# A change to a kernel

A Trainium2 kernel in raw Bass. Each change is traced through the code before it is run; then its result is given, and at the end why.

## The inputs

From the reference program:

~~~python
kernel_name = 'mk_metaformer_d2_conv_nhwc768_r4_4c4161'
~~~

The reference program's inputs, by name, type and shape:

~~~text
x: float32 [8, 16, 16, 192]
L0_conv_qkv_w: float32 [576, 192]
L0_conv_qkv_b: float32 [576]
L0_conv_proj_w: float32 [192, 192]
L0_conv_proj_b: float32 [192]
L0_conv_rel_pos_h: float32 [27, 16]
L0_conv_rel_pos_w: float32 [27, 16]
L0_ffn_in_weight: float32 [768, 192]
L0_ffn_in_bias: float32 [768]
L0_ffn_out_weight: float32 [768, 192]
L1_conv_w1: complex64 [4, 48, 48]
L1_conv_b1: complex64 [4, 48]
L1_conv_w2: complex64 [4, 48, 48]
L1_conv_b2: complex64 [4, 48]
L1_conv_Wb: float32 [192, 192]
L1_conv_bb: float32 [192]
L1_ffn_gate_w: float32 [8, 192]
L1_ffn_w1: float32 [8, 192, 768]
L1_ffn_b1: float32 [8, 768]
L1_ffn_w2: float32 [8, 768, 192]
L1_ffn_b2: float32 [8, 192]
~~~

## The kernel

This version passes the check below. Parts that the changes do not touch are left out, as marked.

~~~python
from contextlib import ExitStack
import concourse.bass as bass
from concourse import mybir
F32 = mybir.dt.float32
BF16 = mybir.dt.bfloat16
I32 = mybir.dt.int32
ALU = mybir.AluOpType
ACT = mybir.ActivationFunctionType
X = mybir.AxisListType.X
ds = bass.ds
P = 128
NIMG = 8
SIDE = 16
TOK = SIDE * SIDE
NTOK = NIMG * TOK
NT = NTOK // P
D = 192
C = 96
WS = 14
WIN = WS * WS
NH = 12
HD = 16
# ... lines 23 to 29 left out
HALF = 64
KROWS = HALF + 48
AUG = 48
HID = 768
HT = HID // P
FREQ = SIDE * (SIDE // 2 + 1)
FT = FREQ // 2
NE = 8
NTILE = 39
CAP = NTOK + P
FREE = NE * CAP
GROUPS = NT // 4
DX = D + 4
XB = 4
W1W = HT * P + HT // 2 * P + HT
BIG = -1.0e30
DOWN, UP = 122144, 181376
MAX_AHEAD = 10
# ... lines 48 to 52 left out
INVERT_AT = 2
TURN_AT = 6
PRODUCT_AT = {3: 0, 4: 1, 6: 2, 8: 3}
def metaformer(nc, a, out):
    with ExitStack() as ctx:
# ... lines 58 to 63 left out
        ps = ctx.enter_context(nc.psum_tensor("ps", [P, 8, 512], F32))
# ... lines 65 to 68 left out
        xs_d = dram("xs_d", (FREE + P, DX))
        x = sb("x", [P, NT, D])
        ident = sb("ident", [P, P])
# ... lines 72 to 111 left out
        def memory(offset, end):
            pos = [offset]
            def place(name, shape, dt=F32):
                t = nc.alloc_sbuf_tensor_at(name, shape, dt, offset=pos[0])
                size = 4
                for n in shape[1:]:
                    size *= n
                pos[0] += -(-size // 32) * 32
                assert pos[0] <= end
                return t
            return place
        w1e = sb("w1e", [P, NE, W1W])
        w2e = sb("w2e", [P, NE, HT, D])
        b2e = sb("b2e", [P, NE, D])
        up = memory(UP, 229376)
# ... lines 127 to 129 left out
        wout = up("wout", [P, HT, D])
        xt = up("xt", [C + 1, 2, 512])
        wb = up("wb", [C + 1, 2, D])
        dft = up("dft", [P, 2, 2 * FREQ])
# ... lines 134 to 138 left out
        down = memory(DOWN, UP)
        xn = down("xn", [P, 4, D])
        xf = down("xf", [C, 2, 2, 2, FREQ])
        y1 = down("y1", [C, 2, 2, 2, FREQ])
# ... lines 143 to 148 stand in the diff
        rev = down("rev", [P, 4, NE])
        step128 = down("step128", [P, NE, 40])
# ... lines 151 to 157 stand in the diff
        rstd4 = down("rstd4", [P, 4])
        g = {n: down("g_" + n, [P, 4, NE]) for n in
             ("logit", "sub", "exp", "prob", "eq", "one1", "one2", "rest", "both", "tot", "cum", "slot", "t")}
        v4 = {n: down("v_" + n, [P, 4]) for n in ("max", "sum", "rsum", "m1", "k1", "m2", "k2", "den", "rden",
                                                  "w1", "w2", "s1", "s2")}
        v8 = {n: down("e_" + n, [P, NE]) for n in ("next", "cnt", "padded", "end")}
        next_i = down("next_i", [P, NE], I32)
        above = down("above", [P, NE, 40])
        ended = down("ended", [P, 40, NE])
# ... lines 167 to 178 stand in the diff
        ys = over_ht("ys", [P, 2, D])
        yb = over_ht("yb", [P, D])
        names = ("spare_ok x_in0 x_in1 x_in2 x_in3 ident_in rel_in w1_in w2_in w3_in "
                 "stat_ok aggr_ok var_ok sd_ok rstd_ok ones_ok zero_ok "
                 "n1 t1 xt1_ok q1_ps k1_ps v1_ps q1_ok k1_ok v1_ok k1_out0 k1_out1 q1_out kp_out "
                 "rel_ps relh_ok relw_ok rel_out0 rel_out1 low_ok k1_low q1_low c_low0 c_low1 "
                 "const_in lb0 lb1 lf0 lf1 v_pair "
                 "m_ps m_red m_turned m_row_ok m_in t_ps t_exp pv o_zero o_tr o_rec o_nrm o_ok o_out o_last0 o_last1 "
# ... lines 187 to 197 stand in the diff
        def keys_stored(eng):
            for k in range(2):
                eng.wait_ge(s[f"k1_out{k}"], 1 + 16 * 4 * (NIMG // 2))
            eng.wait_ge(s["kp_out"], 64)
        def rel_copies(eng, copy, r):
            kind = r % 2
            out_ = rels[:, kind, :].rearrange("p (b t) -> p b t", b=NIMG)
            for j in range(4):
                eng.wait_ge(s["rel_ps"], 4 * r + j + 1)
                bank = ps[0:84, 4 * kind + j, :]
                if kind == 0:
                    rows = bank.rearrange("p (r x) -> p r x", r=4)
                    n = NIMG * WS
                    copy(out_[:, :, 4 * WS * j:4 * WS * (j + 1)].rearrange("p b (r w) -> p r b w", r=4),
                         rows[:, :, 0:n].rearrange("p r (b w) -> p r b w", b=NIMG), "relh_ok")
                    copy(out_[:, :, MAINC + 8 * j:MAINC + 8 * (j + 1)].rearrange("p b (r w) -> p r b w", r=4),
                         rows[:, :, n:P].rearrange("p r (b w) -> p r b w", b=NIMG), "relh_ok")
# ... lines 215 to 229 left out
        def _(sp):
            for name in from_one:
                sp.sem_inc(s[name], 1)
# ... lines 233 to 236 left out
            sp.dma_start(ident[:], a["ident"]).then_inc(s["ident_in"], 16)
# ... lines 238 to 248 left out
            sp.dma_start(xs_d[FREE:, :], a["free_rows"]).then_inc(s["free_in"], 16)
            with sp.Fori(0, NIMG // 2) as it:
                for u in range(2):
                    sp.wait_ge(s["k1_low"], 1 + 2 * it + u + 1)
                    for gq in range(2):
                        sp.dma_start(k_d[0][gq * C:(gq + 1) * C, ds(PAD0 + KBLK * u + it * (2 * KBLK), KBLK)],
                                     kst[:, u, gq, :]).then_inc(s[f"k1_out{u}"], 16)
                        sp.dma_start(k_d[1][gq * C:(gq + 1) * C, ds(PAD0 + KBLK * u + it * (2 * KBLK), KBLK)],
# ... lines 257 to 274 left out
            def load_pair(p, n, low, queries_keys=True, positions=True):
                Q, K = (qb, kb) if low else (qa, ka)
                for e in range(2):
                    r = e * HALF
                    sq = s[("lb" if low else "lf") + str(n)]
                    if queries_keys:
                        sp.dma_start(Q[r:r + HD, n, :], q_d[low][ds(HD * e + 2 * HD * p, HD), :]).then_inc(sq, 16)
                        sp.dma_start(K[r:r + HD, n, :], k_d[low][ds(HD * e + 2 * HD * p, HD), :]).then_inc(sq, 16)
                    if positions:
                        for kind in range(2):
                            sp.dma_start(Q[r + HD + WS * kind:r + HD + WS * (kind + 1), n, :],
                                         rel_d[low][kind][ds(WS * e + 2 * WS * p, WS), :]).then_inc(sq, 16)
# ... lines 287 to 304 left out
            for e in range(2):
                for kind in range(2):
                    first = e * HALF + HD + WS * kind
                    sp.dma_start(qb[first:first + WS, 0, :], lowr[WS * e:WS * e + WS, kind, :]
# ... lines 309 to 321 left out
            def store_outputs(p, to_dram):
                sp.wait_ge(s["o_ok"], 1 + 2 * p + 2)
                for par in range(2):
                    for e in range(2):
# ... lines 326 to 329 left out
                        else:
                            first = HD * e + 2 * HD * p - C
                            dst = ao[first:first + HD, 1, :]
# ... lines 333 to 347 left out
            for k in range(2):
                sp.wait_ge(s["o_ok"], 1 + 2 * (NPAIR - 1) + k + 1)
                for par in range(2):
                    for e in range(2):
                        r = HALF * par + 32 * e
                        rows = slice(C - 2 * HD + HD * e, C - HD + HD * e)
                        dst = ao[rows, 1, 4 * TOK * k:4 * TOK * (k + 1)].rearrange("p (q par t) -> p q par t", q=2, par=2)
                        sp.dma_start(dst[:, :, par, :], ot[r:r + HD, k, :].rearrange("p (q t) -> p q t", q=2)
                                     ).then_inc(s[f"o_last{k}"], 16)
            sp.wait_ge(s["o_out"], 1 + 64 * (NPAIR - 1))
# ... lines 358 to 364 stand in the diff
                sp.dma_start(w2e[:, e, :, :], a["w2e"][:, e, :, :]).then_inc(s["w3_in"], 16)
            sp.dma_start(b2e[:].rearrange("p e d -> p (e d)"), a["b2e"].broadcast_to([P, NE * D])).then_inc(s["w3_in"], 16)
            sp.wait_ge(s["res"], 1 + 3 * NT // 2)
            sp.dma_start(out[0:NT].rearrange("t p d -> p t d"), x[:]).then_inc(s["res_out"], 16)
            sp.dma_start(out[NT], a["free_rows"][:, 0:D]).then_inc(s["res_out"], 16)
            sp.wait_ge(s["g_run"], GROUPS + 1)
            for e in range(NE):
                first = sp.value_load(next_i[0:1, e:e + 1], min_val=0, max_val=FREE - P)
                sp.dma_start(xs_d[ds(first, P), :], a["free_rows"]).then_inc(s["free_in"], 16)
            def first_slot_of(j):
                return sp.value_load(tile_slot[0:1, ds(j, 1)], min_val=0, max_val=FREE)
            def load_rows(j, b, first=None):
                if first is None:
                    first = first_slot_of(j)
                sp.dma_start(xs[:, b, :], xs_d[ds(first, P), :]).then_inc(s[f"xs_in{b}"], 16)
            sp.wait_ge(s["g_tab"], 2)
            firsts = [first_slot_of(j) for j in range(XB)]
            sp.wait_ge(s["free_in"], 16 * (NE + 1))
            sp.wait_ge(s["sc"], 16 * 2 * NT)
            for j in range(XB):
                load_rows(j, j, firsts[j])
            rounds = NTILE // XB - 1
            with sp.Fori(0, rounds) as it:
                for u in range(XB):
                    sp.wait_ge(s["e_ys"], 1 + XB * it + u + 1)
                    load_rows(XB * it + XB + u, u)
            for j in range(XB * (rounds + 1), NTILE):
                sp.wait_ge(s["e_ys"], 1 + j - XB + 1)
                load_rows(j, j % XB)
        @block.gpsimd
        def _(pool):
# ... lines 396 to 412 left out
            def values(p, nbuf):
                for lo, hi, rows in ((0, 2 * NIMG, 98), (2 * NIMG, 3 * NIMG + 1, P)):
                    nc.gpsimd.tensor_copy(
                        vp[0:rows, nbuf, lo:hi, :, 0:HD],
                        v_all[0:rows, lo:hi, ds(p * 32, 32)].rearrange("p k (e d) -> p k e d", e=2)
# ... lines 418 to 441 left out
            nc.gpsimd.dma_start(ab2[:], a["ab2"].broadcast_to([FT, 4 * C])).then_inc(s["w2_in"], 16)
            pool.wait_ge(s["w2_in"], 16 * 13)
            late_op(nc.gpsimd.tensor_scalar(aw1[:, :, 2, :], aw1[:, :, 1, :], -1.0, None, ALU.mult))
            late_op(nc.gpsimd.tensor_scalar(aw2[:, :, 1, 0, :], aw2[:, :, 0, 1, :], -1.0, None, ALU.mult))
            with pool.Fori(0, NPAIR // 2 - 1) as it:
                for nbuf in range(2):
                    pool.wait_ge(s["pv"], 1 + 10 * it + 5 * nbuf + 5)
                    values(2 * it + 2 + nbuf, nbuf)
            for k in range(2):
# ... lines 451 to 476 stand in the diff
                nc.scalar.activation(dst, src, ACT.Copy).then_inc(s[done], 1)
            prepared = [0]
            def prepare(func):
# ... lines 480 to 493 left out
            def queries(i, u, first):
                act.wait_ge(s["q1_ps"], i + 1)
                copy(qt[:, :, ds(first, TOK)], ps[0:C, 2, :].rearrange("p (g t) -> p g t", g=2), "q1_ok")
            turned_image(0, 0)
            deviation(4, NT)
            with act.Fori(0, NIMG // 2 - 1) as it:
# ... lines 500 to 530 left out
            with act.Fori(0, NPAIR // 2 - 1) as it:
# ... lines 532 to 543 left out
            def gelus(it):
                for m in range(HT):
                    act.wait_ge(s["h_ps"], it * (HT // 2) + m // 2 + 1)
                    if m == 0:
                        act.wait_ge(s["f_ps"], 1 + it * 2)
                    nc.scalar.activation(ht[:, m, :], ps[:, 2 + m % 4, :], ACT.Gelu,
                                         bias=win[:, W1W - HT + m:W1W - HT + m + 1]).then_inc(s["h_ok"], 1)
            def spectrum(it, chunks=(0, 1)):
                for k in [2 * c + i for c in chunks for i in range(2)]:
                    act.wait_ge(s["a_x"], 1 + it * 4 + k + 1)
                    copy(xf[:, k // 2, k % 2, :, :].rearrange("p r f -> p (r f)"), ps[0:C, 2 + k, 0:2 * FREQ], "a_xf")
            def rectified(it):
                for k in range(4):
                    act.wait_ge(s["a_p1"], it * 4 + k + 1)
                    nc.scalar.activation(y1[:, k // 2, k % 2, :, :].rearrange("p i f -> p (i f)"),
                                         ps[0:C, 2 + k, 0:2 * FREQ], ACT.Relu,
# ... lines 560 to 570 left out
            def mixing(it):
                spectrum(it, (0,))
                root(it - 1)
                act.wait_ge(s["a_out"], 1 + it * 2)
                turned_tokens(it + GROUPS)
# ... lines 576 to 605 left out
            def gelu(j, u):
                act.wait_ge(s["e_h"], j + 1)
                for m in range(HT):
                    nc.scalar.activation(hts[:, u, m, :], ps[:, 1 + 2 * u + m % 2, m // 2 * P:(m // 2 + 1) * P],
                                         ACT.Gelu, bias=wst[:, u, W1W - HT + m:W1W - HT + m + 1]).then_inc(s["e_g"], 1)
            def turned(j):
                act.wait_ge(s["e_t"], j + 1)
# ... lines 613 to 624 left out
        def _(dve):
            def stats(t):
                nc.vector.bn_stats(stat[:, ds(t, 1), :], x[:, ds(t, 1), :]).then_inc(s["stat_ok"], 1)
# ... lines 628 to 632 left out
            def variances(n, lo, hi, eps):
# ... lines 634 to 638 left out
                nc.vector.tensor_scalar(rstd[:, lo:hi], mv[:, lo:hi, 1], eps, None, ALU.add).then_inc(s["var_ok"], 1)
# ... lines 640 to 661 left out
            def keys_values(i, u, outs, t2):
# ... lines 663 to 672 left out
                nc.vector.tensor_copy(v_all[:, ds(i + 2 * NIMG, 1), :], ps[:, 6:7, 0:D]).then_inc(s["v1_ok"], 1)
# ... lines 674 to 681 left out
            nc.vector.tensor_scalar(kpad[:], ps[0:C, 3, 0:2 * PAD0].rearrange("p (g t) -> p g t", g=2), HD ** -0.5, None,
                                    ALU.mult).then_inc(s["k1_ok"], 1)
# ... lines 684 to 715 left out
            def sums_out(p, k, step):
# ... lines 717 to 723 left out
                elif step == 2:
                    dve.wait_ge(s["o_rec"], done + 1)
                    nc.vector.tensor_tensor(by_block(onr[:])[:, :, 0:HD], by_block(ott[:])[:, :, 0:HD],
                                            rinv[:].unsqueeze(2).broadcast_to([P, 16, HD]), ALU.mult
# ... lines 728 to 733 left out
            def pair(p, n):
                first = p == 0
                for mu in range(MAX_AHEAD, 20):
                    step = mu - MAX_AHEAD - INVERT_AT
                    if 0 <= step < 4 and not first:
                        sums_out(p - 1, 1, step)
                    if p + 1 < NPAIR:
                        maxima(p + 1, 1 - n, mu)
                for mu in range(MAX_AHEAD):
                    if p + 2 < NPAIR:
                        maxima(p + 2, n, mu)
                    step = mu - MAX_AHEAD + 4
                    if step >= 0:
                        sums_out(p, 0, step)
# ... lines 748 to 756 left out
            for step in range(4):
                sums_out(NPAIR - 1, 1, step)
            def carry_wait():
                nc.vector.tensor_copy(carry4[:], ident[0:1, 0:1])
            def onto_residual(t, bank, made, group_tile=None):
                xi = x[:, ds(t, 2), :]
                nc.vector.tensor_tensor(xi, xi, ps[:, bank, 0:2 * D].rearrange("p (k d) -> p k d", k=2), ALU.add
# ... lines 764 to 767 left out
                for k in range(2):
                    if group_tile is None:
                        stats(t + k)
                    else:
                        nc.vector.bn_stats(st4[:, group_tile + k, :], x[:, ds(t + k, 1), :]).then_inc(s["n_stat"], 1)
# ... lines 773 to 791 left out
            with dve.Fori(0, GROUPS - 1) as it:
# ... lines 793 to 797 left out
            dve.wait_ge(s["t4"], 1 + GROUPS)
            normals(0)
            residual("f_ps", NT // 2, GROUPS - 1)
            variances(3, NT - 4, NT, 1e-6)
            inv_std(NT - 4, NT)
            def biases(it):
                for k in range(4):
                    dve.wait_ge(s["a_p2"], it * 4 + k + 1)
                    nc.vector.tensor_tensor(y2[:, k // 2, k % 2, :], ps[0:FT, 2 + k, 0:4 * C], ab2[:], ALU.add
                                            ).then_inc(s["a_y2"], 1)
            tt, red = nc.vector.tensor_tensor, nc.vector.tensor_reduce
# ... lines 809 to 813 left out
            def per8(v):
                return v.unsqueeze(2).broadcast_to([P, 4, NE])
# ... lines 816 to 819 left out
            def mixed(it):
                for k in range(2):
                    dve.wait_ge(s["a_out"], 1 + it * 2 + k + 1)
                    onto_residual(it * 4 + 2 * k, 6 + k, NT + it * 2 + k, 2 * k)
                dve.wait_ge(s["n_stat"], 4 * it + 4)
                carry_wait()
                for k in range(4):
# ... lines 827 to 843 stand in the diff
                link(group, red(v4["max"][:], g["logit"][:], X, ALU.max))
                link(group, tt(g["sub"][:], g["logit"][:], per8(v4["max"][:]), ALU.subtract))
                dve.wait_ge(s["g_exp"], group + 1)
                link(group, red(v4["sum"][:], g["exp"][:], X, ALU.add))
                link(group, nc.vector.reciprocal(v4["rsum"][:], v4["sum"][:]))
                link(group, tt(g["prob"][:], g["exp"][:], per8(v4["rsum"][:]), ALU.mult))
                def pick(p_, m, k_, one):
                    link(group, red(v4[m][:], g[p_][:], X, ALU.max))
                    link(group, tt(g["eq"][:], g[p_][:], per8(v4[m][:]), ALU.is_equal))
                    link(group, tt(g["t"][:], g["eq"][:], rev[:], ALU.mult))
                    link(group, red(v4[k_][:], g["t"][:], X, ALU.max))
                    link(group, tt(g[one][:], rev[:], per8(v4[k_][:]), ALU.is_equal))
                pick("prob", "m1", "k1", "one1")
                link(group, nc.vector.scalar_tensor_tensor(g["rest"][:], g["one1"][:], -2.0, g["prob"][:],
                                                           ALU.mult, ALU.add))
                pick("rest", "m2", "k2", "one2")
                tt(g["both"][:], g["one1"][:], g["one2"][:], ALU.add).then_inc(s["g_both"], 1)
                link(group, tt(v4["den"][:], v4["m1"][:], v4["m2"][:], ALU.add))
                link(group, nc.vector.tensor_scalar(v4["den"][:], v4["den"][:], 1e-9, None, ALU.add))
# ... lines 863 to 872 stand in the diff
                link(group, nc.vector.tensor_tensor_scan(flat(g["cum"]), scan0[:].rearrange("p e t -> p (e t)"),
                                                         flat(g["tot"]), 0.0, ALU.mult, ALU.add))
                link(group, tt(flat(g["t"]), flat(g["cum"]), flat(g["tot"]), ALU.subtract))
                link(group, tt(g["slot"][:], by_expert(g["t"]).rearrange("p e t -> p t e"),
                               v8["next"][:].unsqueeze(1).broadcast_to([P, 4, NE]), ALU.add))
                link(group, tt(g["slot"][:], g["slot"][:],
                               ps[:, 1, 0:4 * NE].rearrange("p (t e) -> p t e", e=NE), ALU.add))
# ... lines 880 to 886 stand in the diff
                token_rows(it - 1)
                if more:
                    dve.wait_ge(s["a_x"], 1 + it * 4 + 4)
                    normals(it + 1)
                choices(it - 1)
                biases(it)
# ... lines 893 to 910 stand in the diff
                ins.then_inc(s["tchain"], 1)
                dve.wait_ge(s["tchain"], steps[0])
            dve.wait_ge(s["g_run"], GROUPS)
            nc.vector.tensor_copy(next_i[:], v8["next"][:]).then_inc(s["g_run"], 1)
            step(tt(v8["cnt"][:], v8["next"][:], first_slot[:], ALU.subtract))
            step(tt(above[:], v8["cnt"][:].unsqueeze(2).broadcast_to([P, NE, 40]), step128[:], ALU.is_gt))
            step(red(v8["padded"][:], above[:], X, ALU.add))
            step(nc.vector.tensor_scalar(v8["padded"][:], v8["padded"][:], float(P), None, ALU.mult))
            step(nc.vector.tensor_tensor_scan(v8["end"][:], ones[:, 0:NE], v8["padded"][:], 0.0, ALU.mult, ALU.add))
            ends = v8["end"][:].unsqueeze(1).broadcast_to([P, 40, NE])
            step(tt(ended[:], ends, step128[:].rearrange("p e j -> p j e"), ALU.is_le))
            step(red(tile["ended"][:], ended[:], X, ALU.add))
            step(nc.vector.tensor_scalar(tile["expert"][:], tile["ended"][:], float(NE - 1), None, ALU.min))
            nc.vector.tensor_copy(texp_i[:], tile["expert"][:]).then_inc(s["g_tab"], 1)
            step(tt(ended[:], ended[:], ends, ALU.mult))
            step(red(tile["begin"][:], ended[:], X, ALU.max))
            step(tt(tile["inside"][:], step128[:, 0, :], tile["begin"][:], ALU.subtract))
            step(nc.vector.tensor_scalar(tile["used"][:], tile["ended"][:], float(NE), None, ALU.is_lt))
            step(tt(tile["inside"][:], tile["inside"][:], tile["used"][:], ALU.mult))
            step(nc.vector.scalar_tensor_tensor(tile["slot"][:], tile["ended"][:], float(CAP), tile["inside"][:],
# ... lines 931 to 936 stand in the diff
                e = dve.value_load(texp_i[0:1, ds(j, 1)], min_val=0, max_val=NE - 1)
                if gelus is not None:
                    dve.wait_ge(s["e_g"], gelus)
                nc.vector.tensor_copy(wst[:, u, :], w1e[:, ds(e, 1), :].rearrange("p o w -> p (o w)")
                                      ).then_inc(s["e_wc"], 1)
            def result(j, b, u, adds):
                e = dve.value_load(texp_i[0:1, ds(j, 1)], min_val=0, max_val=NE - 1)
                dve.wait_ge(s["e_y"], j + 1)
# ... lines 945 to 951 stand in the diff
                dve.wait_ge(s["e_wd"], j + 1)
                tt(wrow[:, 1:2], wrow[:, 0:1], xs[:, b, D + 1:D + 2], ALU.add).then_inc(s["e_w"], 1)
                dve.wait_ge(s["e_w"], j + 1)
                nc.vector.tensor_scalar(ys[:, u, :], yb[:], wrow[:, 1:2], None, ALU.mult).then_inc(s["e_ys"], 1)
            for j in range(2):
# ... lines 957 to 971 stand in the diff
            def two(dst, lhs, rhs):
                mm(dst, lhs(0)[0:C], rhs(0)[0:C], start=True, stop=False)
                return mm(dst, lhs(1), rhs(1), start=False, stop=True)
            pe.wait_ge(s["ident_in"], 16)
            pe.wait_ge(s["zero_ok"], 4)
            def turn_image(i, u, first=False):
                pe.wait_ge(s["n1"], 2 * i + 2)
                if not first:
                    pe.wait_ge(s["xt1_ok"], i)
                for k in range(2):
                    for c in range(2):
                        last = nc.tensor.transpose(ps[0:C, u, c * TOK + k * P:c * TOK + (k + 1) * P],
                                                   xn1[:, u, k, c * C:(c + 1) * C], ident[:])
# ... lines 985 to 1004 left out
            turn_image(0, 0, first=True)
            pe.wait_ge(s["w1_in"], 32)
            with pe.Fori(0, NIMG // 2 - 1) as it:
# ... lines 1008 to 1024 left out
            def relative(r):
                gq, kind = r // 2, r % 2
                qi = qt[:, gq, :].rearrange("p (b t) -> p b t", b=NIMG)
                for j in range(4):
# ... lines 1029 to 1031 left out
                    for q in range(4):
# ... lines 1033 to 1039 left out
                        elif i < WS:
# ... lines 1041 to 1071 left out
            def max_turn(p, n):
# ... lines 1073 to 1077 left out
                nc.tensor.transpose(ps[0:8, MAX_BANKS[2], 2 * P:3 * P], nege[:, n, :], ident[:]).then_inc(s["m_turned"], 1)
# ... lines 1079 to 1132 left out
            def pair(p, n):
                first = p == 0
                for j in range(10):
# ... lines 1136 to 1143 left out
                    if j == 0:
                        if not first:
# ... lines 1146 to 1172 left out
            def project(i, bank):
                for k in range(2):
                    last = two(ps[:, bank, k * D:(k + 1) * D], lambda c: ao[:, c, ds(i * TOK + k * P, P)],
                               lambda c: wproj[:, c, :])
                last.then_inc(s["p_ps"], 1)
            def turn(src):
                for c in range(2):
                    for k in range(4):
                        last = nc.tensor.transpose(ps[0:C, c, k * P:(k + 1) * P], src[:, k, c * C:(c + 1) * C], ident[:])
# ... lines 1182 to 1195 left out
            def turn_hidden(src):
                for c in range(2):
                    for k in range(4):
                        last = nc.tensor.transpose(ps[:, c, k * P:(k + 1) * P], src[:, k, 64 * c:64 * c + P], ident[:])
                last.then_inc(s["t4"], 1)
            def hidden_layer(it):
                pe.wait_ge(s["xt4_ok"], it * 2 + 2)
                for i in range(HT // 2):
                    if i == 2:
                        pe.wait_ge(s["h_ok"], it * HT + 2)
                    banks = [2 + (2 * i + q) % 4 for q in range(2)]
                    for q in range(2):
                        m = 2 * i + q
                        mm(ps[:, banks[q], :], win[:, m * P:(m + 1) * P], xh[:, 1 - q, :], start=True, stop=False)
                    for q in range(2):
                        half = (HT + i) * P
# ... lines 1212 to 1222 stand in the diff
            tokens_normal(0)
            turn_hidden(xn)
# ... lines 1225 to 1239 stand in the diff
                    c, i = k // 2, k % 2
                    for q in range(2):
                        last = mm(ps[0:C, 2 + k, 0:2 * FREQ], xn[:, 2 * i + q, c * C:(c + 1) * C], dft[:, q, :],
                                  start=(q == 0), stop=(q == 1))
                    last.then_inc(s["a_x"], 1)
            def mix(k):
                for c in range(2):
                    rows = C + c
                    mm(ps[:, 6 + k // 2, (k % 2) * D:(k % 2 + 1) * D], xt[0:rows, c, k * P:(k + 1) * P],
                       wb[0:rows, c, :], start=(c == 0), stop=False)
            def first_layer(it, c):
                for part in range(2):
# ... lines 1252 to 1254 left out
                    dst = ps[0:C, 2 + k, 0:2 * FREQ]
                    mm(dst, aw1[:, c, part, :], xf[:, c, :, 0, :], start=True, stop=False)
                    mm(dst, aw1[:, c, (2, 0)[part], :], xf[:, c, :, 1, :], start=False, stop=True).then_inc(s["a_p1"], 1)
            def second_layer(it):
                pe.wait_ge(s["xt4_ok"], 2 * GROUPS + it * 2 + 2)
# ... lines 1260 to 1270 left out
            def inverse(it, i):
                for k in (2 * i, 2 * i + 1):
                    q = k % 2
                    if q == 0:
                        pe.wait_ge(s["a_y2"], 1 + it * 4 + 2 * i + 2)
                    else:
                        mix(k)
                    for f in range(2):
                        for r in range(2):
                            last = mm(ps[:, 6 + i, q * D:(q + 1) * D], idft[:, f, r, q * P:(q + 1) * P],
                                      y2[:, i, f, :].rearrange("p (c r d) -> p c r d", c=2, r=2)[:, :, r, :],
# ... lines 1282 to 1292 stand in the diff
                for k in range(4):
                    for c in range(2):
                        last = mm(ps[:, 0, k * NE:(k + 1) * NE], xtm[:, c, k * P:(k + 1) * P], gate[:, c, :],
                                  start=(c == 0), stop=(c == 1))
# ... lines 1297 to 1302 left out
            def mixing(it, more):
                forward(it)
                first_layer(it, 0)
                pe.wait_ge(s["xt4_ok"], 2 * GROUPS + it * 2 + 2)
                turn_rows(it - 1)
# ... lines 1308 to 1311 left out
                inverse(it, 0)
                if more:
                    tokens_normal(GROUPS + 1 + it)
                    pe.wait_ge(s["g_slot"], 2 * it)
# ... lines 1316 to 1322 stand in the diff
            first_layer(0, 1)
            second_layer(0)
            inverse(0, 0)
# ... lines 1326 to 1335 stand in the diff
            pe.wait_ge(s["w3_in"], 16 * (2 * NE + 1))
            def turn_x(j, u, loaded):
                pe.wait_ge(s[f"xs_in{u}"], loaded)
                pe.wait_ge(s["e_xt"], j)
                for c in range(2):
                    last = nc.tensor.transpose(ps[:, 0, c * P:(c + 1) * P], xs[:, u, 64 * c:64 * c + P], ident[:])
                last.then_inc(s["e_t"], 1)
            def first(j, u, gelus):
                pe.wait_ge(s["e_wc"], j + 1)
                pe.wait_ge(s["e_xt"], j + 1)
                if gelus is not None:
                    pe.wait_ge(s["e_g"], gelus)
                def hidden(m):
                    return ps[:, 1 + 2 * u + m % 2, m // 2 * P:(m // 2 + 1) * P]
                for m in range(HT):
                    mm(hidden(m), wst[:, u, m * P:(m + 1) * P], xst[:, 1 - m % 2, :], start=(m < 2), stop=False,
                       skip_group_check=True)
                for m in range(HT):
                    r = slice(64 * (m % 2), 64 * (m % 2) + 64)
                    half = (HT + m // 2) * P
                    last = mm(hidden(m), wst[r, u, half:half + P], xst[r, m % 2, :], start=False, stop=True,
                              skip_group_check=True)
                last.then_inc(s["e_h"], 1)
            def second(j, u):
                e = pe.value_load(texp_i[0:1, ds(j, 1)], min_val=0, max_val=NE - 1)
                pe.wait_ge(s["e_g"], HT * (j + 1))
                pe.wait_ge(s["e_ys"], 1 + j)
                for k in range(HT):
                    last = mm(ps[:, 5, 0:D], hts[:, u, k, :], w2e[:, ds(e, 1), k, :], start=(k == 0), stop=(k == HT - 1))
                last.then_inc(s["e_y"], 1)
            turn_x(0, 0, 16)
            first(0, 0, None)
            turn_x(1, 1, 16)
            first(1, 1, None)
            turn_x(2, 2, 16)
            second(0, 0)
            with pe.Fori(0, (NTILE - 3) // XB) as it:
                for u in range(XB):
                    j = XB * it + u + 2
                    first(j, u % 2, HT * (XB * it + u + 1))
                    turn_x(XB * it + u + 3, (u + 3) % XB, it * 16 + 16 * (1 + (u + 3) // XB))
                    second(XB * it + u + 1, (u + 1) % 2)
            first(NTILE - 1, (NTILE - 1) % 2, HT * (NTILE - 2))
            second(NTILE - 2, (NTILE - 2) % 2)
            second(NTILE - 1, (NTILE - 1) % 2)
def constants():
    import numpy as np
    order = window_order()
# ... lines 1384 to 1409 left out
    spec = np.fft.rfftn(eye, axes=(1, 2), norm="ortho").reshape(TOK, FREQ)
    dft = np.concatenate([spec.real, spec.imag], 1)[order].astype(np.float32)
    fe = np.eye(FREQ).reshape(FREQ, SIDE, SIDE // 2 + 1)
    inv = [np.fft.irfftn(fe * z, s=(SIDE, SIDE), axes=(1, 2), norm="ortho").reshape(FREQ, TOK)[:, order]
# ... lines 1414 to 1416 left out
    scan0 = np.ones((P, NE, 4), np.float32)
    scan0[:, :, 0] = 0
    free_rows = np.zeros((P, DX), np.float32)
    free_rows[:, D] = NTOK + np.arange(P)
    return {
        "ident": np.eye(P, dtype=np.float32),
        "kconst": kconst, "qconst": qconst,
        "dft": dft.reshape(2, P, 2 * FREQ).transpose(1, 0, 2),
        "idft": idft.reshape(2, FT, 2, TOK).transpose(1, 0, 2, 3),
        "tri": np.triu(np.ones((P, P), np.float32), 1),
        "rev": np.broadcast_to(np.arange(NE, 0, -1, dtype=np.float32), (P, 4, NE)),
        "step128": np.broadcast_to(P * j, (P, NE, 40)),
        "first_slot": np.broadcast_to(CAP * np.arange(NE, dtype=np.float32), (P, NE)),
# ... lines 1430 to 1435 stand in the diff
    grid = np.arange(TOK).reshape(SIDE, SIDE)
    return np.concatenate([grid[:, :WS].reshape(-1), grid[:, WS:].reshape(-1)])
def chunked(w, bias=None):
# ... lines 1439 to 1445 left out
def packed(w, b):
    import numpy as np
    cols = w.reshape(D, HT, P)
    full = [cols[64:, m] if m % 2 == 0 else cols[:P, m] for m in range(HT)]
    half = [np.concatenate([cols[:64, m], cols[P:, m + 1]]) for m in range(0, HT, 2)]
    return np.concatenate(full + half + [b.reshape(HT, P).T], 1)
# ... lines 1452 to 1458 left out
def layout(v):
    import numpy as np
    order = window_order()
# ... lines 1462 to 1469 left out
    arr["wout"] = v["L0_ffn_out_weight"].reshape(HT, P, D).transpose(1, 0, 2)
# ... lines 1471 to 1473 left out
    w1, w2 = parts(np.ascontiguousarray(v["L1_conv_w1"])), parts(np.ascontiguousarray(v["L1_conv_w2"]))
    arr["aw1"], arr["aw2"] = (
        np.stack([np.stack([diagonal(w[2 * c:2 * c + 2, :, :, r]) for r in range(2)], 1) for c in range(2)], 1)
        for w in (w1, w2))
# ... lines 1478 to 1482 left out
    arr["w2e"] = v["L1_ffn_w2"].reshape(NE, HT, P, D).transpose(2, 0, 1, 3)
# ... lines 1484 to 1499 left out
~~~

## The check

Each version is built for the chip and then run in the instruction-level simulator with its race detector on. The run must end, and the outputs must be finite and agree with the reference within bounds. A version can fail by a data race, a semaphore race, a deadlock, NaN or inf, wrong values, a read of memory that it has not written, or a refusal by the build. The simulator fills memory that was never written with NaN and refuses most reads of bytes that still belong to an earlier tile.

## Change 1, to the kernel above

~~~diff
--- before.py
+++ after.py
@@ -143,6 +143,9 @@
         y2 = down("y2", [FT, 2, 2, 4 * C])
         ht = down("ht", [P, HT, 512])
         xh = down("xh", [P, 2, 512])
+        xh_at = DOWN + 4 * (4 * D + 2 * 4 * 2 * FREQ + 16 * C + HT * 512)
+        over_xh = memory(xh_at, xh_at + 4 * 2 * 512)
+        ht_end = memory(xh_at - 2 * 4 * 4 * DX, xh_at)
         gate = down("gate", [C, 2, NE])
         tri = down("tri", [P, P])
         ones = down("ones", [P, P])
@@ -151,7 +154,7 @@
         scan0 = down("scan0", [P, NE, 4])
         first_slot = down("first_slot", [P, NE])
         places = down("places", [P, NT])
-        slot_i = [down(f"slot_i{k}", [P, 2, 4], I32) for k in range(2)]
+        slot_i = [down(f"slot_i{k}", [P, 2, 4], I32) for k in range(GROUPS)]
         place_i = down("place_i", [P, 2], I32)
         st4 = down("st4", [P, 4, 6])
         mv4 = down("mv4", [P, 4, 2])
@@ -167,12 +170,16 @@
         tile = {n: down("tile_" + n, [P, 40]) for n in ("ended", "begin", "used", "inside", "slot", "expert", "rev")}
         tile_slot = down("tile_slot_i", [P, 40], I32)
         texp_i = down("texp_i", [P, 40], I32)
+        adds = down("adds", [P, 40])
+        add_base = down("add_base", [P, 40])
+        add_wait = down("add_wait_i", [P, 40], I32)
         wrow = down("wrow", [P, 2])
-        rows = [down(f"rows{k}", [P, 4, DX]) for k in range(2)]
+        rows3 = down("rows3", [P, 4, DX])
         carry4 = down("carry4", [1, 1])
         xtm = down("xtm", [C, 2, 512])
         xst = down("xst", [P, 2, P])
-        over_ht = memory(DOWN + 4 * 4 * D, DOWN + 4 * (4 * D + 2 * 4 * 2 * FREQ + 2 * 4 * 2 * FREQ + 16 * C + HT * 512))
+        rows = [over_xh("rows0", [P, 4, DX])] + [ht_end(f"rows{k}", [P, 4, DX]) for k in (1, 2)] + [rows3]
+        over_ht = memory(DOWN + 4 * 4 * D, xh_at - 2 * 4 * 4 * DX)
         xs = over_ht("xs", [P, XB, DX])
         wst = over_ht("wst", [P, 2, W1W])
         hts = over_ht("hts", [P, 2, HT, P])
@@ -187,11 +194,11 @@
                  "ao_in p_ps res n4 t4 xt4_ok h_ps h_ok f_ps "
                  "a_x a_xf a_p1 a_y1 a_p2 a_y2 a_out moe_in xz "
                  "n_stat n_aggr n_var n_sd n_inv g_n g_t g_xt g_ps gchain g_exp g_both g_col g_rank g_run g_slot g_tab sc "
-                 "scattered tchain free_in res_out "
-                 "xs_in0 xs_in1 xs_in2 xs_in3 e_t e_xt e_wc e_h e_g e_y e_yb e_place e_wd e_w e_ys added")
+                 "tchain free_in res_out "
+                 "xs_in0 xs_in1 xs_in2 xs_in3 e_t e_xt e_wc e_h e_g e_y e_yb e_place e_wd e_w e_ys added0 added1")
         s = {n: sem(n) for n in names.split()}
         from_one = ("xt1_ok q1_ok k1_ok k1_low v1_ok t1 k1_out0 k1_out1 o_ok t_exp pv o_out res t4 f_ps "
-                    "a_x a_y2 a_out scattered e_ys").split()
+                    "a_x a_y2 a_out e_ys").split()
         block = ctx.enter_context(nc.Block())
         def rel_done(eng, r):
             eng.wait_ge(s[("relh_ok", "relw_ok")[r % 2]], (8, 5)[r % 2] * (r // 2 + 1))
@@ -358,7 +365,7 @@
             for k in range(2):
                 sp.wait_ge(s[f"o_last{k}"], 64)
             for dst, name in ((gate, "gate"), (tri, "tri"), (rev, "rev"), (step128, "step128"),
-                              (scan0, "scan0"), (first_slot, "first_slot"), (places, "places")):
+                              (scan0, "scan0"), (first_slot, "first_slot"), (places, "places"), (add_base, "add_base")):
                 sp.dma_start(dst[:], a[name]).then_inc(s["moe_in"], 16)
             for e in range(NE):
                 sp.dma_start(w1e[:, e, :], a["w1e"][:, e, :]).then_inc(s["w3_in"], 16)
@@ -451,26 +458,32 @@
                 pool.wait_ge(s[f"o_last{k}"], 64)
             nc.gpsimd.memset(ones[:], 1.0).then_inc(s["xz"], 1)
             for group in range(GROUPS):
-                last = group == GROUPS - 1
                 pool.wait_ge(s["g_slot"], 2 * group + 2)
                 pool.wait_ge(s["g_col"], 4 * group + 4)
                 for t in range(4):
                     for k in range(2):
                         nc.gpsimd.indirect_dma_start(
-                            xs_d[:, :], bass.IndirectOffsetOnAxis(ap=slot_i[last][:, k, t:t + 1], axis=0),
-                            rows[last][:, t, :], None).then_inc(s["sc"], 16)
-                pool.wait_ge(s["sc"], 128 * (group + 1))
-                pool.sem_inc(s["scattered"], 1)
+                            xs_d[:, :], bass.IndirectOffsetOnAxis(ap=slot_i[group][:, k, t:t + 1], axis=0),
+                            rows[group][:, t, :], None).then_inc(s["sc"], 16)
+            pool.wait_ge(s["g_tab"], 3)
             pool.wait_ge(s["res_out"], 32)
             acc = out.rearrange("t p d -> (t p) d")
             for j in range(NTILE):
+                u = j % 2
+                if j >= 2:
+                    pool.wait_ge(s[f"added{u}"], 16 * (j // 2))
+                if j >= 3:
+                    first = pool.value_load(add_wait[0:1, j:j + 1], min_val=16, max_val=16 * NTILE)
                 pool.wait_ge(s["e_ys"], 1 + j + 1)
-                if j:
-                    pool.wait_ge(s["added"], 16 * j)
+                if j >= 3:
+                    pool.wait_ge(s[f"added{1 - u}"], first)
+                elif j:
+                    pool.wait_ge(s[f"added{1 - u}"], 16)
                 nc.gpsimd.indirect_dma_start(
                     acc, bass.IndirectOffsetOnAxis(ap=place_i[:, j % 2:j % 2 + 1], axis=0), ys[:, j % 2, :], None,
-                    compute_op=ALU.add).then_inc(s["added"], 16)
-            pool.wait_ge(s["added"], 16 * NTILE)
+                    compute_op=ALU.add).then_inc(s[f"added{u}"], 16)
+            for u in range(2):
+                pool.wait_ge(s[f"added{u}"], 16 * ((NTILE + 1 - u) // 2))
         @block.scalar
         def _(act):
             def copy(dst, src, done):
@@ -827,17 +840,15 @@
                     nc.vector.bn_aggr(mv4[:, k, :], st4[:, k, :]).then_inc(s["n_aggr"], 1)
                 dve.wait_ge(s["n_aggr"], 4 * it + 4)
                 nc.vector.tensor_scalar(rstd4[:], mv4[:, :, 1], 1e-5, None, ALU.add).then_inc(s["n_var"], 1)
-            def token_rows(group, last=False):
+            def token_rows(group):
                 dve.wait_ge(s["n_sd"], group + 1)
                 nc.vector.reciprocal(rstd4[:], rstd4[:]).then_inc(s["n_inv"], 1)
-                if not last:
-                    dve.wait_ge(s["scattered"], 1 + group)
                 dve.wait_ge(s["n_inv"], group + 1)
                 for k in range(4):
-                    nc.vector.tensor_scalar(rows[last][:, k:k + 1, 0:D], x[:, ds(group * 4 + k, 1), :], mv4[:, k, 0:1],
+                    nc.vector.tensor_scalar(rows[group][:, k:k + 1, 0:D], x[:, ds(group * 4 + k, 1), :], mv4[:, k, 0:1],
                                             rstd4[:, k:k + 1], ALU.subtract, ALU.mult).then_inc(s["g_n"], 1)
-                nc.vector.tensor_copy(rows[last][:, :, D], places[:, ds(group * 4, 4)]).then_inc(s["g_col"], 1)
-            def choices(group, last=False):
+                nc.vector.tensor_copy(rows[group][:, :, D], places[:, ds(group * 4, 4)]).then_inc(s["g_col"], 1)
+            def choices(group):
                 chain[0] = 0
                 dve.wait_ge(s["g_ps"], group + 1)
                 link(group, nc.vector.tensor_copy(flat(g["logit"]), ps[:, 0, 0:4 * NE]))
@@ -863,10 +874,10 @@
                 link(group, nc.vector.reciprocal(v4["rden"][:], v4["den"][:]))
                 link(group, tt(v4["w1"][:], v4["m1"][:], v4["rden"][:], ALU.mult))
                 link(group, tt(v4["w2"][:], v4["m2"][:], v4["rden"][:], ALU.mult))
-                nc.vector.tensor_copy(rows[last][:, :, D + 1], v4["w2"][:]).then_inc(s["g_col"], 1)
-                tt(rows[last][:, :, D + 2], v4["w1"][:], v4["w2"][:], ALU.subtract).then_inc(s["g_col"], 1)
-                nc.vector.tensor_copy(rows[last][:, :, D + 3], v4["k1"][:]).then_inc(s["g_col"], 1)
-            def slots(group, last=False):
+                nc.vector.tensor_copy(rows[group][:, :, D + 1], v4["w2"][:]).then_inc(s["g_col"], 1)
+                tt(rows[group][:, :, D + 2], v4["w1"][:], v4["w2"][:], ALU.subtract).then_inc(s["g_col"], 1)
+                nc.vector.tensor_copy(rows[group][:, :, D + 3], v4["k1"][:]).then_inc(s["g_col"], 1)
+            def slots(group):
                 dve.wait_ge(s["g_rank"], 2 * group + 2)
                 link(group, nc.vector.tensor_copy(by_expert(g["tot"]),
                                                   ps[:, 1, 4 * NE:8 * NE].rearrange("p (t e) -> p e t", e=NE)))
@@ -880,7 +891,7 @@
                 for k, one in enumerate(("one1", "one2")):
                     link(group, tt(g["t"][:], g["slot"][:], g[one][:], ALU.mult))
                     link(group, red(v4[f"s{k + 1}"][:], g["t"][:], X, ALU.add))
-                    nc.vector.tensor_copy(slot_i[last][:, k, :], v4[f"s{k + 1}"][:]).then_inc(s["g_slot"], 1)
+                    nc.vector.tensor_copy(slot_i[group][:, k, :], v4[f"s{k + 1}"][:]).then_inc(s["g_slot"], 1)
                 tt(v8["next"][:], v8["next"][:], by_expert(g["cum"])[:, :, 3], ALU.add).then_inc(s["g_run"], 1)
                 assert chain[0] == LINKS
             def mixing(it, more):
@@ -893,18 +904,18 @@
                 slots(it - 1)
                 mixed(it)
             dve.wait_ge(s["w2_in"], 16 * 13)
-            dve.wait_ge(s["moe_in"], 16 * 7)
+            dve.wait_ge(s["moe_in"], 16 * 8)
             nc.vector.tensor_copy(v8["next"][:], first_slot[:])
             dve.wait_ge(s["a_x"], 1 + 4)
             normals(1)
             biases(0)
             mixed(0)
-            with dve.Fori(1, GROUPS - 1) as it:
+            for it in range(1, GROUPS - 1):
                 mixing(it, True)
             mixing(GROUPS - 1, False)
-            token_rows(GROUPS - 1, True)
-            choices(GROUPS - 1, True)
-            slots(GROUPS - 1, True)
+            token_rows(GROUPS - 1)
+            choices(GROUPS - 1)
+            slots(GROUPS - 1)
             steps = [0]
             def step(ins):
                 steps[0] += 1
@@ -931,6 +942,11 @@
                                                 ALU.mult, ALU.add))
             nc.vector.tensor_copy(tile_slot[:], tile["slot"][:]).then_inc(s["g_tab"], 1)
             step(nc.vector.tensor_scalar(tile["rev"][:], tile["expert"][:], -1.0, float(NE), ALU.mult, ALU.add))
+            step(tt(adds[:, 1:40], tile["ended"][:, 1:40], tile["ended"][:, 0:39], ALU.not_equal))
+            step(nc.vector.scalar_tensor_tensor(adds[:, 1:40], tile["ended"][:, 1:40], float(NE), adds[:, 1:40],
+                                                ALU.is_ge, ALU.max))
+            step(nc.vector.scalar_tensor_tensor(adds[:, 1:40], adds[:, 1:40], 16.0, add_base[:, 1:40], ALU.mult, ALU.add))
+            nc.vector.tensor_copy(add_wait[:, 1:40], adds[:, 1:40]).then_inc(s["g_tab"], 1)
             dve.wait_ge(s["g_tab"], 2)
             dve.wait_ge(s["w3_in"], 16 * (2 * NE + 1))
             def weights(j, u, gelus):
@@ -945,7 +961,7 @@
                 nc.vector.tensor_tensor(yb[:], ps[:, 5, 0:D], b2e[:, ds(e, 1), :].rearrange("p o d -> p (o d)"),
                                         ALU.add).then_inc(s["e_yb"], 1)
                 if adds is not None:
-                    dve.wait_ge(s["added"], 16 * adds)
+                    dve.wait_ge(s[f"added{u}"], adds)
                 nc.vector.tensor_copy(place_i[:, u:u + 1], xs[:, b, D:D + 1]).then_inc(s["e_place"], 1)
                 nc.vector.scalar_tensor_tensor(wrow[:, 0:1], xs[:, b, D + 3:D + 4], tile["rev"][:, ds(j, 1)],
                                                xs[:, b, D + 2:D + 3], ALU.is_equal, ALU.mult).then_inc(s["e_wd"], 1)
@@ -957,15 +973,15 @@
                 weights(j, j, None)
             for j in range(XB):
                 weights(j + 2, j % 2, HT * (j + 1))
-                result(j, j, j % 2, j - 1 if j >= 2 else None)
+                result(j, j, j % 2, 16 * (j // 2) if j >= 2 else None)
             with dve.Fori(1, NTILE // XB) as it:
                 for u in range(XB):
                     weights(XB * it + u + 2, u % 2, HT * (XB * it + u + 1))
-                    result(XB * it + u, u, u % 2, XB * it + u - 1)
+                    result(XB * it + u, u, u % 2, (16 * XB // 2) * it + 16 * (u // 2))
             for j in range(XB * (NTILE // XB), NTILE):
                 if j + 2 < NTILE:
                     weights(j + 2, j % 2, HT * (j + 1))
-                result(j, j % XB, j % 2, j - 1)
+                result(j, j % XB, j % 2, 16 * (j // 2))
         @block.tensor
         def _(pe):
             mm = nc.tensor.matmul
@@ -1212,11 +1228,12 @@
                         r = slice(64 * q, 64 * q + 64)
                         last = mm(ps[:, banks[q], :], win[r, half:half + P], xh[r, q, :], start=False, stop=True)
                     last.then_inc(s["h_ps"], 1)
-                pe.wait_ge(s["h_ok"], it * HT + HT)
                 pe.wait_ge(s["res"], 1 + NT // 2 + it * 2)
-            def output_layer(half):
+            def output_layer(it, half):
                 for k in (2 * half, 2 * half + 1):
                     for m in range(HT):
+                        if k == 0:
+                            pe.wait_ge(s["h_ok"], it * HT + m + 1)
                         last = mm(ps[:, 6 + half, (k % 2) * D:(k % 2 + 1) * D], ht[:, m, k * P:(k + 1) * P],
                                   wout[:, m, :], start=(m == 0), stop=(m == HT - 1))
                 last.then_inc(s["f_ps"], 1)
@@ -1225,15 +1242,15 @@
             pe.wait_ge(s["res"], 1 + NT // 2)
             for it in range(GROUPS - 1):
                 hidden_layer(it)
-                output_layer(0)
+                output_layer(it, 0)
                 tokens_normal(it + 1)
                 turn_hidden(xn)
-                output_layer(1)
+                output_layer(it, 1)
             hidden_layer(GROUPS - 1)
-            output_layer(0)
+            output_layer(GROUPS - 1, 0)
             tokens_normal(GROUPS)
             turn(xn)
-            output_layer(1)
+            output_layer(GROUPS - 1, 1)
             def forward(it):
                 pe.wait_ge(s["a_y2"], 1 + it * 4)
                 for k in range(4):
@@ -1282,11 +1299,11 @@
                                       start=False, stop=(f == 1 and r == 1))
                     if q == 1:
                         last.then_inc(s["a_out"], 1)
-            def turn_rows(group, own=False):
+            def turn_rows(group):
                 pe.wait_ge(s["g_n"], 4 * group + 4)
                 for c in range(2):
                     for k in range(4):
-                        last = nc.tensor.transpose(ps[0:C, c, k * P:(k + 1) * P], rows[own][:, k, c * C:(c + 1) * C], ident[:])
+                        last = nc.tensor.transpose(ps[0:C, c, k * P:(k + 1) * P], rows[group][:, k, c * C:(c + 1) * C], ident[:])
                 last.then_inc(s["g_t"], 1)
             def gates(group):
                 pe.wait_ge(s["g_xt"], 2 * group + 2)
@@ -1316,7 +1333,7 @@
                     turn(xn)
                 inverse(it, 1)
             pe.wait_ge(s["h_ok"], GROUPS * HT)
-            pe.wait_ge(s["moe_in"], 16 * 7)
+            pe.wait_ge(s["moe_in"], 16 * 8)
             pe.wait_ge(s["xz"], 1)
             forward(0)
             first_layer(0, 0)
@@ -1326,10 +1343,10 @@
             tokens_normal(GROUPS + 1)
             turn(xn)
             inverse(0, 1)
-            with pe.Fori(1, GROUPS - 1) as it:
+            for it in range(1, GROUPS - 1):
                 mixing(it, True)
             mixing(GROUPS - 1, False)
-            turn_rows(GROUPS - 1, True)
+            turn_rows(GROUPS - 1)
             gates(GROUPS - 1)
             ranks(GROUPS - 1)
             pe.wait_ge(s["g_tab"], 1)
@@ -1430,6 +1447,7 @@
         "scan0": scan0,
         "places": np.arange(NTOK, dtype=np.float32).reshape(NT, P).T,
         "free_rows": free_rows,
+        "add_base": np.broadcast_to(16 * ((np.maximum(j, 1) - 1) // 2), (P, 40)),
     }
 def window_order():
     import numpy as np
~~~

### Trace

1. The diff, hunk by hunk.
- New placers `over_xh` (bytes of `xh`) and `ht_end` (6272 bytes below `xh_at`).
- `slot_i` grows from 2 to 4 buffers.
- New `adds`, `add_base`, `add_wait`. `rows` becomes four buffers: `rows0` over `xh`, `rows1` and `rows2` in `ht_end`, `rows3` its own. `over_ht` now ends at `xh_at - 6272`.
- Semaphores: `scattered` removed, `added` split into `added0`, `added1`.
- SP: an eighth load on `moe_in`.
- Pool: scatters indexed by group, the `sc` wait and the `scattered` increment removed; new waits `g_tab >= 3`, `added{u}`, and a wait on a loaded value.
- DVE: `token_rows`, `choices`, `slots` indexed by group; `moe_in >= 128`; loop unrolled.
- DVE: four instructions build `add_wait`, third `g_tab` increment; `result` waits on `added{u}`.
- PE: `h_ok` wait moved into `output_layer`, per m; `turn_rows` by group; `moe_in >= 128`; loop unrolled.
- Host: constant `add_base`.

2. Is `xh_at` the address of `xh`? FREQ = 144, C = 96. `xn` is 3072 bytes, `xf` and `y1` are 8·144·4 = 4608 each, `y2` is 16·96·4 = 6144, `ht` is 6·512·4 = 12288. The sum is 30720. The formula gives 4·(768 + 2304 + 1536 + 3072) = 30720. They agree. The old end was 4·9984 = 39936, larger, so the old `over_ht` ran over `xh` and beyond.

3. Does `over_ht` still fit? The room is 30720 − 6272 − 3072 = 21376. DX = 196, W1W = 768 + 384 + 6 = 1158. `xs` 3136, `wst` 9264 rounded to 9280, `hts` 6144, `ys` 1536, `yb` 768: 20864, inside 21376. `rows0` is 3136 of 4096; `ht_end` holds exactly 2·3136.

4. Does `down` fit in UP − DOWN = 59232? One `rows` buffer leaves (−3136). Added are two `slot_i` (64) and three tables of 160 (480). The total shrinks.

5. Is `rows0` written while `xh` is still in use? `token_rows(0)` runs in DVE `mixing(1)`, after `mixed(0)`, which waits `a_out >= 1 + 2`. PE raises `a_out` on a matmul of `inverse(0, ·)`, after the last `hidden_layer` matmuls. The Trainium skill, "TensorE: Matmul & The Clock Gate", states that matmuls start and end in program order, so the reads of `xh` are complete. The writes of `xh` were awaited by `xt4_ok`. The lines that write `xh` are left out, but the mixing stage uses `xt` and `xtm`.

6. `rows1` and `rows2` lie in the last 6272 bytes of `ht` (part of m = 2 to 5). The gelu writes are covered by PE's `h_ok >= GROUPS * HT` before `forward(0)`; the matmul reads by `output_layer(3, 1)` precede `inverse(0)`. `token_rows(1)` follows `mixed(1)`. They do not overlap `y2`, which ends at the start of `ht`. Every column 0 to D+3 is written under the new name before the scatter: `g_col >= 4·group + 4` and `g_slot`, the latter downstream of `g_n` through PE.

7. What goes with the removed waits? `scattered` protected reuse of `rows[0]` and `slot_i[0]`; each group now owns its buffers, each written once. The `sc` semaphore now has up to 32 DMAs in flight. Its one remaining waiter is SP: `sp.wait_ge(s["sc"], 16 * 2 * NT)` = 512, the full total 4·8·16, which only all completions reach. `xs` loads follow it, and `over_ht` does not touch any `rows`. Scatter slots are distinct across groups, since `next` advances per group.

8. `g_tab` now has three increments, all from DVE instructions: `texp_i`, `tile_slot`, `add_wait`. PE waits 1, SP and DVE wait 2, Pool waits 3. The `step` waits on `tchain` lie between them, so each count names one increment. `dve.wait_ge(s["g_tab"], 2)` now follows the third increment's issue but still covers the first two. The three steps are chained, so the copy reads a finished `adds`. Column 0 of `add_wait` is never written; Pool loads only j ≥ 3. The operands are fp32 in SBUF, the output an int32 cast as for `tile_slot`. `add_base` arrives under `moe_in >= 128`, the full total.

9. The value: `add_wait[j] = 16·((j−1)//2) + 16·flag`, flag 1 when `ended` changes or the tile is unused. j = 3: 16 or 32 on `added0` (tiles 0, 2): 32 means tile 2 done, 16 means tile 0 done. j = 4: 16 or 32 on `added1` (tiles 1, 3). j = 38: 288 or 304 on `added1`, whose tiles 1 to 37 number 19, total 304. All values lie in [16, 624] and are reachable, so no hang. j = 1 waits `added1-u` = `added0 >= 16`; j = 2 waits `added1 >= 16` and `added0 >= 16`. Final waits: 16·20 and 16·19, the tile counts.

10. Do two accumulating DMAs in flight hit the same rows? The Trainium skill, "DMA: Bandwidth & Descriptors", warns that such an overlap loses additions. With flag 0, tiles j−1 and j belong to one expert, and j−2 and j−3 are done. A token appears once per expert. Padding rows carry places NTOK + p and sit only in the expert's last tile; tile j−1 of the same expert is full. So the rows are disjoint. The AP `acc` names the whole output, so a detector judging by declared range would object; the removal of the `sc` wait raises the same question for `xs_d`, where eight scatters already overlapped in flight.

11. Can a wait be met by different increments? Tile j issues only after `added{u} >= 16·(j//2)`, so one DMA at most is in flight per semaphore and completion counts are exact. The flag-0 wait at tile j, value 16·((j−1)//2) on `added{1-u}`, is the same value Pool already awaited at tile j−1 (j = 4: tile 3 waited `added1 >= 16`). It is satisfied by earlier increments known to Pool. DVE's `result(j)` waits `added{u} >= 16·(j//2)`: j = 6 in the loop, it = 1, u = 2, gives 32 + 16 = 48, tiles 0, 2, 4. The `u` inside `result` is the passed `u % 2`. Tile j's increment follows `e_ys`, raised after this wait, so the order holds, and `ys`, `place_i` are free.

12. The moved `h_ok` wait. At k = 0, matmul m waits `h_ok >= 6·it + m + 1`, the gelu writing `ht[:, m]`; after m = 5 all six are done, before k = 1, `turn_hidden` and the next `hidden_layer` writing banks 2 to 5. Output goes to bank 6, which gelus (banks 2 to 5) do not read; `res` still guards bank 6. Gelus of the next round wait on `f_ps`, unchanged.

13. Unrolled loops: `mixing` was already called with integer `it`, so all counts evaluate identically.

14. No fault certain on the printed lines was found. The riskiest new access is the pair of overlapping accumulates into `out`, closed by the `added{1 - u}` wait on `first` whenever the expert changes. A race report there, or a semaphore objection to the register wait, remains possible. The forecast is a pass.

Verdict before the run: it passes the check (chance of passing: 66 in 100).

### Result

The version passed the check. It also gave the right result on a Trainium2 chip.

## Why change 1 passed

A near version failed with a data race:

~~~text
RaceCondition: Single-core race (core 0)
READ(out) without proper synchronization with prior op WRITE(out) that updates added0 to 304, but this READ only waited on added0 >= 288. Both are SDMA packets (numbered per (queue, engine) ring, over the whole run, in the order their producers registered them): prior is packet #81 on SWDGE queue 0 (qPoolDynamic) engine 11; current is packet #82 on SWDGE queue 0 (qPoolDynamic) engine 0: different SDMA engines of one queue, and nothing but a waited semaphore orders packets across engines. Remedy: wait the earlier DMA's semaphore before issuing the later one, or keep every packet of one destinat [cut]
[cut]
~~~

From that version to this one:

~~~diff
--- before.py
+++ after.py
@@ -943,5 +943,7 @@
             nc.vector.tensor_copy(tile_slot[:], tile["slot"][:]).then_inc(s["g_tab"], 1)
             step(nc.vector.tensor_scalar(tile["rev"][:], tile["expert"][:], -1.0, float(NE), ALU.mult, ALU.add))
-            step(tt(adds[:, 1:40], tile["expert"][:, 1:40], tile["expert"][:, 0:39], ALU.not_equal))
+            step(tt(adds[:, 1:40], tile["ended"][:, 1:40], tile["ended"][:, 0:39], ALU.not_equal))
+            step(nc.vector.scalar_tensor_tensor(adds[:, 1:40], tile["ended"][:, 1:40], float(NE), adds[:, 1:40],
+                                                ALU.is_ge, ALU.max))
             step(nc.vector.scalar_tensor_tensor(adds[:, 1:40], adds[:, 1:40], 16.0, add_base[:, 1:40], ALU.mult, ALU.add))
             nc.vector.tensor_copy(add_wait[:, 1:40], adds[:, 1:40]).then_inc(s["g_tab"], 1)
~~~

The riskiest place is the accumulating `indirect_dma_start` into `acc`, where tiles j−1 and j may now be in flight together. The Trainium skill, "DMA: Bandwidth & Descriptors", states that an accumulate beside another access of the same bytes can lose a write unless the earlier semaphore is awaited. The message names the same remedy. Before the change, `pool.wait_ge(s["added"], 16 * j)` ordered every pair.

The near version took the flag from `tile["expert"]`, which is `ended` capped at `NE - 1`, so an unused tile (`ended` = 8) looks like expert 7. Unused tiles load slot `FREE`, whose `free_rows` carry places `NTOK + np.arange(P)`. The padding of an expert's last tile carries the same places. In the message, `added0` reaching 304 = 16·19 is tile 36, and 288 = 16·((37−1)//2) is tile 37's wait with flag 0. The flags of the two versions differ only at unused tiles, so tile 37 is unused; tile 36 is likely expert 7's padded last tile.

The passing code compares `tile["ended"][:, 1:40]` with `tile["ended"][:, 0:39]`, and the `ALU.is_ge, ALU.max` step also sets the flag for every unused tile. Tile 37 then waits for 288 + 16 = 304. Two consecutive unused tiles are covered by the `is_ge` step alone; a version without only that step was not run.

The trace in hindsight. Steps 9 and 10 decided it, with the flag read as set "when `ended` changes or the tile is unused". Step 10 is false in saying that padding rows "sit only in the expert's last tile": an unused tile loads slot `FREE` and is 128 padding rows, the likely collision in the near version. The finding survives because flag 0 excludes unused tiles. Step 14 named only the expert change. The numbers recount correctly, but step 2 is wrong that the old `over_ht` ran over `xh`: only its limit lay past `xh`, and its tiles ended at 3072 + 20864 = 23936, below 30720. Step 5 rested on left-out lines for the writes of `xh`. The pass settles two doubts for this run: the detector did not object to the whole-range `acc`, nor to the wait on `first`.

To carry over. When a computed flag lets consecutive accumulating scatters overlap, check that it forces the wait for every pair that shares destination rows, padding and unused tiles included. An index capped by `min` hides the step from the last expert to the unused tiles.
